# A change to a kernel

A Trainium2 kernel in raw Bass. Each change is traced through the code before it is run; then its result is given, and at the end why.

## The inputs

From the reference program:

~~~python
kernel_name = 'mk_macaron_d2_jaxref_r8_3f34ee'
~~~

The reference program's inputs, by name, type and shape:

~~~text
L0_attn_X: float32 [8, 256, 128]
L0_attn_Wq: float32 [128, 1024]
L0_attn_Wk: float32 [128, 256]
L0_attn_Wv: float32 [128, 256]
L0_attn_Wo: float32 [1024, 128]
L0_ffn_Wg: float32 [128, 8]
L0_ffn_bg: float32 [8]
L0_ffn_W0: float32 [8, 128, 512]
L0_ffn_b0: float32 [8, 512]
L0_ffn_W1: float32 [8, 128, 512]
L0_ffn_b1: float32 [8, 512]
L0_ffn_W2: float32 [8, 512, 128]
L0_ffn_b2: float32 [8, 128]
L1_attn_w: float32 [128]
L1_attn_u: float32 [128]
L1_attn_rk: float32 [128]
L1_attn_rv: float32 [128]
L1_attn_rr: float32 [128]
L1_attn_crk: float32 [128]
L1_attn_crr: float32 [128]
L1_attn_Wk: float32 [128, 128]
L1_attn_Wv: float32 [128, 128]
L1_attn_Wr: float32 [128, 128]
L1_attn_Wck: float32 [512, 128]
L1_attn_Wcv: float32 [128, 512]
L1_attn_Wcr: float32 [128, 128]
L1_attn_ln1_g: float32 [128]
L1_attn_ln1_b: float32 [128]
L1_attn_ln2_g: float32 [128]
L1_attn_ln2_b: float32 [128]
L1_ffn_W1: float32 [8, 128, 512]
L1_ffn_b1: float32 [8, 512]
L1_ffn_W2: float32 [8, 512, 128]
L1_ffn_b2: float32 [8, 128]
L1_ffn_gate_W: float32 [128, 8]
L1_ffn_shared_W: float32 [128, 128]
L1_ffn_shared_b: float32 [128]
L1_ffn_gamma: float32 [128]
L1_ffn_beta: float32 [128]
~~~

## The kernel

This version passes the check below. Parts that the changes do not touch are left out, as marked.

~~~python
import concourse.bass as bass
from concourse import mybir
from contextlib import ExitStack
F32 = mybir.dt.float32
R32 = mybir.dt.float32r
U32 = mybir.dt.uint32
I32 = mybir.dt.int32
ALU = mybir.AluOpType
ACT = mybir.ActivationFunctionType
AX = mybir.AxisListType
P = 128
B, T, D = 8, 256, 128
NT = B * T // P
NBLK = 4
# ... lines 15 to 17 left out
HC = 4
EPS = 1e-5
TS = P
HALVES = 2
HT = NT // HALVES
HB = NBLK // HALVES
HTILE = (2 * HT * P + E * (TS - 1)) // TS
NTILE = HALVES * HTILE
WSLOTS, XSLOTS, YSLOTS, AHEAD, LAG = 5, 6, 4, 4, 3
FIRST_OFF = HT * E
# ... lines 28 to 30 left out
GLU_COLS = 3 * 512 + 2 * HC + 1
MLP_COLS = 2 * 512 + HC + 1
HD, KVH = 64, 4
QW, SINK, WK = 29, 4, 60
QB = -(-T // QW)
KEYS = SINK + WK
ROWS = 4 * QW
LEFT = WK - QW
XAW = LEFT + QB * QW
# ... lines 40 to 43 left out
QCOL, KCOL, VCOL, OCOL = 0, 1024, 1280, 1536
# ... lines 45 to 49 left out
class Moe:
    def __init__(self, name, gated):
        self.name, self.gated = name, gated
        self.ups = 2 if gated else 1
        self.cols = GLU_COLS if gated else MLP_COLS
        self.wcols = (self.ups + 1) * 512
        self.bias_lin = self.wcols
        self.bias_act = self.wcols + HC * (self.ups - 1)
        self.bias_out = self.bias_act + HC
        self.combine_scale = 0.5 if gated else 1.0
        self.func = ACT.Silu if gated else ACT.Gelu
def signals_of_one_use(kind, what):
    if kind in ("glu", "mlp"):
        if what in ("_logits", "_incl", "_offs", "_offs_read", "_te", "_pos", "_gap", "_tanh"):
            return HALVES
        if what in ("_xs0", "_xs1"):
            return 16 * 2 * HT
        if what.startswith("_y_in"):
            return 16 * 2 * TPB
        if what == "_act":
            return HC * NTILE
    return NBLK
OF_ONE_KIND = ("_act", "_shared", "_shared_act", "_out_var", "_out_rstd")
class Stage:
    def __init__(self, kind, use, moe_use):
        self.kind, self.use, self.moe_use = kind, use, moe_use
    def tile(self, j):
        return NTILE * self.moe_use + j
    def half(self, h):
        return HALVES * self.moe_use + h
    def shared(self, what):
        return self.kind in ("glu", "mlp") and what not in OF_ONE_KIND
    def __add__(self, what):
        return ("moe" if self.shared(what) else self.kind) + what
# ... lines 84 to 92 stand in the diff
                  attn_pack, rwkv_pack, rwkv_cols, out, stages=("glu", "attn", "glu", "mlp", "rwkv", "mlp")):
    ctx = ExitStack()
    with ctx:
        def sb(name, shape, dt=F32):
            return ctx.enter_context(nc.sbuf_tensor(name, shape, dt))
        sems = {}
        def sem(name):
            if name not in sems:
                sems[name] = ctx.enter_context(nc.semaphore(name))
            return sems[name]
        x_tok = sb("x_tok", [P, NT, D])
        ident = sb("ident", [P, P])
        one = sb("one", [P, 1])
        neghalf = sb("neghalf", [P, TPB])
        stats = sb("stats", [P, 5, TPB, 6])
        meanvar = sb("meanvar", [P, 5, TPB, 2])
        var_eps = sb("var_eps", [P, 5, TPB])
        rstd = sb("rstd", [P, 5, TPB])
        var2 = sb("var2", [P, 2, 2, TPB])
        rstd2 = sb("rstd2", [P, 2, 2, TPB])
        mix_cols = sb("mix_cols", [P, N_COLS])
        one_minus = sb("one_minus", [P, 5])
        half_u = sb("half_u", [P, 1])
        xn_tok = sb("xn_tok", [P, 2, TPB, D])
        xs_dram = [nc.dram_tensor(f"xs_rows{h}", [HTILE * TS, D], F32) for h in range(HALVES)]
        ys_dram = [nc.dram_tensor(f"ys_rows{h}", [HTILE * TS, D], F32) for h in range(HALVES)]
        v_rows = nc.dram_tensor("v_rows", [2 * NBLK * 2 * XAW, 256], F32)
# ... lines 120 to 125 left out
        not_first = sb("not_first", [P, E, HT])
# ... lines 127 to 133 left out
        logits = sb("logits", [P, E, HT])
        top = sb("top", [P, 2, HT])
        first8 = sb("first8", [P, 2, HT])
        pick = sb("pick", [P, E, HT])
        chosen = sb("chosen", [P, 2, E, HT])
        incl = sb("incl", [P, E, HT])
        rank = sb("rank", [P, E, HT])
        place2 = sb("place2", [P, 2, E, HT])
# ... lines 142 to 148 left out
        pos = sb("pos", [P, 2, HT])
        pos_i = sb("pos_i", [P, HALVES, 2 * HT], U32)
        gap = sb("gap", [P, HALVES, HT])
        tanh_gap = sb("tanh_gap", [P, HALVES, HT])
        w_tok = sb("w_tok", [P, 2, HT])
# ... lines 154 to 172 left out
        q_sb, k_sb, v_sb, xa_h, xa_l, kd, vd, y_sb, scores, probs, probsT, rowmax, rowsum, rowinv, wo_T = shared_place(
# ... lines 174 to 176 left out
            ("kd", [P, 2, 2, XAW], F32), ("vd", [P, 2, TPB, 2, 2, HD], F32), ("y_sb", [P, 2, 8, QPAD], F32),
# ... lines 178 to 181 left out
        attn_raw, zero_rows = sh_flat[:, 0:OCOL], sh_flat[:, OCOL:OCOL + 256]
        def overlapped(x):
            first = x[:, :, 0:WK]
            return bass.AP(first.tensor, first.offset, [list(first.ap[0]), list(first.ap[1]), [QW, QB], [1, WK]])
        (kf, vf, rf, t1, t2, mm, ss, aa, qf, zf, xa, xb_f, xin, relu, kc, sig, outs) = shared_place(
            ("kf", [P, B, T], F32), ("vf", [P, B, T], F32), ("rf", [P, B, T], F32), ("t1", [P, B, T], F32),
            ("t2", [P, B, T], F32), ("mm", [P, B, T + 1], F32), ("ss", [P, B, T + 1], F32), ("aa", [P, B, T + 1], F32),
            ("qf", [P, B, T], F32), ("zf", [P, B, T], F32), ("xa", [P, 2, 2, T + 1], F32), ("xb", [P, 2, 2, T + 1], F32),
            ("xin", [P, NT, D], F32), ("relu", [P, 2, BC], F32), ("kc", [P, 4, BC], F32), ("sig", [P, 2, BC], F32),
            ("outs", [P, 2, BC], F32))
        order = [(Stage(kind, stages[:n].count(kind), sum(k in ("glu", "mlp") for k in stages[:n])), kind)
                 for n, kind in enumerate(stages)]
        def prepared(n):
            return n > 0 and order[n][1] == "rwkv" and order[n - 1][1] == "mlp"
        def feeds(n):
            return n + 1 < len(order) and prepared(n + 1)
        def is_moe(n):
            return 0 <= n < len(order) and order[n][1] in ("glu", "mlp")
        def x_done(n):
            return sem(order[n][0] + "_x_done")
        def x_at(n, blocks):
            return order[n][0].at("_x_done", blocks)
        def wait_x(engine, n, blocks):
            if n >= 0:
                engine.wait_ge(x_done(n), x_at(n, blocks))
            else:
                for b in range(blocks):
                    engine.wait_ge(sem(f"x_in{b}"), 16)
        def loop_done(engine, n):
            if is_moe(n):
                engine.wait_ge(sem(order[n][0] + "_yo"), order[n][0].tile(NTILE))
            else:
                wait_x(engine, n, NBLK)
        def entry_bank(n, h):
# ... lines 216 to 228 stand in the diff
            ins.then_inc(sem("dve_chain"), 1)
            nc.vector.wait_ge(sem("dve_chain"), chain[0])
        block = ctx.enter_context(nc.Block())
        def rstd_pool(pool, st, name, n, slot=0):
            pool.wait_ge(sem(st + (name + "_var")), st.at(name + "_var", n + 1))
            pool.tensor_tensor(rstd[:, slot, :], var_eps[:, slot, :], neghalf[:, :], ALU.pow).then_inc(
                sem(st + (name + "_rstd")), 1)
        def three(pe, dst, w_h, w_l, v_h, v_l, start=True, stop=True):
            nc.tensor.matmul(dst, w_h, v_h, start=start, stop=False)
            nc.tensor.matmul(dst, w_h, v_l, start=False, stop=False)
            return nc.tensor.matmul(dst, w_l, v_h, start=False, stop=stop)
        def moments(v, st, name, src, slot=0):
            for t in range(TPB):
                ins = nc.vector.bn_stats(stats[:, slot, t, :], src(t))
            link(ins)
            for t in range(TPB):
                ins = nc.vector.bn_aggr(meanvar[:, slot, t, :], stats[:, slot, t, :])
            link(ins)
            nc.vector.tensor_scalar_add(var_eps[:, slot, :], meanvar[:, slot, :, 1], EPS).then_inc(
                sem(st + (name + "_var")), 1)
        def normalise(v, st, name, src, n, slot=0, dst=None):
            v.wait_ge(sem(st + (name + "_rstd")), st.at(name + "_rstd", n + 1))
            dst = dst or (lambda t: xn_tok[:, slot, t, :])
            for t in range(TPB):
# ... lines 253 to 255 left out
        def layernorm(v, st, name, src, n, dst=None):
# ... lines 257 to 261 left out
        def tile_weights(sp, st, m, j):
            g = st.tile(j)
            slot, h = g % WSLOTS, j // HTILE
            pack = glu_pack if m.gated else mlp_pack
            if j % HTILE == 0:
                sp.wait_ge(sem(st + "_te"), st.at("_te", h + 1))
            if g >= WSLOTS:
                sp.wait_ge(sem(st + "_ysb"), g - WSLOTS + 1)
            e = sp.value_load(te_i[0:1, h, j % HTILE:j % HTILE + 1], min_val=0, max_val=E - 1)
            sp.dma_start(wt[:, slot, 0:m.cols], pack[:, bass.ds(e * m.cols, m.cols)]).then_inc(
                sem(f"w_in{slot}"), 16)
        def tile_rows_in(sp, st, j):
            g = st.tile(j)
            slot, h = g % XSLOTS, j // HTILE
            if j % HTILE == 0:
                sp.wait_ge(sem(st + f"_xs{h}"), st.at(f"_xs{h}", 16 * 2 * HT))
            if g >= XSLOTS:
                sp.wait_ge(sem(st + "_gT"), g - XSLOTS + 1)
            at = j % HTILE * TS
            sp.dma_start(xg[:, slot, :], xs_dram[h].ap()[at:at + TS, :]).then_inc(sem(f"xg_in{slot}"), 16)
        def tile_rows_out(sp, st, j):
            g = st.tile(j)
            at = j % HTILE * TS
            sp.wait_ge(sem(st + "_yo"), g + 1)
            sp.dma_start(ys_dram[j // HTILE].ap()[at:at + TS, :], yo[:, g % YSLOTS, :]).then_inc(
# ... lines 287 to 298 stand in the diff
            if n and order[n - 1][1] == "attn":
                before = order[n - 1][0]
                sp.wait_ge(sem(before + "_y"), before.at("_y", NBLK * QB))
            if n and order[n - 1][1] == "rwkv":
                before = order[n - 1][0]
# ... lines 304 to 311 stand in the diff
                if j + AHEAD < NTILE:
                    tile_rows_in(sp, st, j + AHEAD)
# ... lines 314 to 321 stand in the diff
            if u == 0:
                pool.wait_ge(sem(st + "_pos"), st.at("_pos", h + 1))
            pool.indirect_dma_start(
                out=xs_dram[h].ap()[:, :], out_offset=bass.IndirectOffsetOnAxis(ap=pos_i[:, h, u:u + 1], axis=0),
                in_=xm_tok[:, HT * h + t, :], in_offset=None, bounds_check=HTILE * TS - 1, oob_is_err=False).then_inc(
                sem(st + f"_xs{h}"), 16)
        def token_gather(pool, n, h, u):
            st = order[n][0]
            t, k = divmod(u, 2)
            if u == 0:
                last = st.tile(HTILE * (h + 1)) - 1
                for slot in range(YSLOTS):
                    pool.wait_ge(sem(f"ys_out{slot}"), 16 * len(range(slot, last + 1, YSLOTS)))
                pool.wait_ge(sem(st + "_xs1"), st.at("_xs1", 16 * 2 * HT))
                if h == 1 and is_moe(n + 1):
                    pool.wait_ge(sem(order[n + 1][0] + "_xs0"), order[n + 1][0].at("_xs0", 16 * 2 * HT))
            pool.indirect_dma_start(
                out=y_in[:, k, t, :], out_offset=None, in_=ys_dram[h].ap()[:, :],
                in_offset=bass.IndirectOffsetOnAxis(ap=pos_i[:, h, k * HT + t:k * HT + t + 1], axis=0)).then_inc(
                sem(st + f"_y_in{HB * h + t // TPB}"), 16)
        def attn_weights(pool):
            pool.wait_ge(sem("attn_in"), 16)
            for c in range(OCOL // 512):
                cols = slice(c * 512, (c + 1) * 512)
                pool.tensor_tensor(ah[:, cols], attn_raw[:, cols], one[:, :].broadcast_to([P, 512]),
                                   ALU.mult).then_inc(sem("attn_w_ready"), 1)
                pool.wait_ge(sem("attn_w_ready"), 2 * c + 1)
                pool.tensor_tensor(al[:, cols], attn_raw[:, cols], ah[:, cols].bitcast(F32),
# ... lines 350 to 379 stand in the diff
                b = HB * h + i
                yield from until(place, at[i])
                act.wait_ge(sem(st + "_xT"), st.at("_xT", b + 1))
                act.activation(xT_sb[h][:, i, :], entry_bank(n, h)[:, :], ACT.Copy).then_inc(sem(st + "_xT_sb"), 1)
        def shares_act(act, n, h):
            st = order[n][0]
            act.wait_ge(sem(st + "_gap"), st.at("_gap", h + 1))
            act.activation(tanh_gap[:, h, :], gap[:, h, :], ACT.Tanh, scale=0.5).then_inc(sem(st + "_tanh"), 1)
        def shared_act(act, st, b):
            act.wait_ge(sem(st + "_shared"), st.at("_shared", b + 1))
            act.activation(sh_tok[:, TPB * b:TPB * (b + 1), :], banks[7][:, :].rearrange("p (t d) -> p t d", d=D),
                           ACT.Gelu).then_inc(sem(st + "_shared_act"), 1)
        def behind_act(act, n, st, m, place):
            p = pace(n)
            if not m.gated:
                for b in range(HB):
                    yield from until(place, p.shared[b] + 1)
                    shared_act(act, st, b)
            yield from entry_act(act, n, 1, place, [x + 1 for x in p.entry_b[0:2]])
            if not m.gated:
                for b in range(HB, NBLK):
                    yield from until(place, p.shared[b] + 1)
                    shared_act(act, st, b)
            if is_moe(n + 1):
                yield from entry_act(act, n + 1, 0, place, [x + 1 for x in p.entry_a[0:2]])
        def moe_act(act, n, st, m):
# ... lines 406 to 409 left out
            def tile_in(j):
# ... lines 411 to 414 left out
                if g >= 2:
                    act.wait_ge(sem(st + "_up"), HC * (g - 1))
                act.activation(xt[:, g % 2, :], XT, ACT.Copy).then_inc(sem(st + "_xt"), 1)
            def chunk(j, c):
                g = st.tile(j)
                k = HC * g + c
                act.wait_ge(sem(st + "_up"), k + 1)
# ... lines 422 to 430 left out
            def tile_out(j):
                g = st.tile(j)
                act.wait_ge(sem(st + "_dn"), HC * (g + 1))
# ... lines 434 to 440 left out
            for j in range(NTILE):
                for c in range(HC):
                    place[0] = HC * j + c
                    chunk(j, c)
                    if c == 1 and j + 1 < NTILE:
# ... lines 446 to 449 left out
            tile_out(NTILE - 1)
# ... lines 451 to 453 left out
            if is_moe(n + 1) or n + 1 == len(order):
                shares_act(act, n, 1)
            if is_moe(n + 1):
                shares_act(act, n + 1, 0)
        def entry_pe(pe, n, h, place, at):
# ... lines 459 to 485 left out
            nc.tensor.matmul(bank[:, OFFS], tri[:, :], incl[:, :, HT - 1], start=True, stop=True)
            nc.tensor.matmul(bank[:, TOTS], ones_sq[:, :], incl[:, :, HT - 1], start=True, stop=True).then_inc(
                sem(st + "_offs"), 1)
        def shared_pe(pe, st, b):
# ... lines 490 to 494 left out
            nc.tensor.matmul(banks[7][:, :], ones_sq[0:1, :], shared_row[0:1, :].unsqueeze(1).broadcast_to([1, TPB, D]),
# ... lines 496 to 500 left out
        def behind_pe(pe, n, st, m, place):
            p = pace(n)
            if not m.gated:
                for b in range(HB):
                    yield from until(place, p.shared[b])
                    shared_pe(pe, st, b)
            yield from entry_pe(pe, n, 1, place, p.entry_b)
            if not m.gated:
                for b in range(HB, NBLK):
                    yield from until(place, p.shared[b])
                    shared_pe(pe, st, b)
            if is_moe(n + 1):
                yield from entry_pe(pe, n + 1, 0, place, p.entry_a)
        def moe_pe(pe, n, st, m):
# ... lines 515 to 520 left out
            elif order[n - 1][1] == "rwkv":
                before = order[n - 1][0]
                pe.wait_ge(sem(before + "_sig"), before.at("_sig", NBLK))
                pe.wait_ge(sem(before + "_relu"), before.at("_relu", HC * NBLK))
# ... lines 525 to 536 left out
            def up(j, c):
                g = st.tile(j)
                k, slot = HC * g + c, g % WSLOTS
# ... lines 540 to 548 left out
                nc.tensor.matmul(banks[c][:, 0:TS], wt[:, slot, o:o + P], xt[:, g % 2, :],
                                 start=True, stop=True).then_inc(sem(st + "_up"), 1)
            def down(q):
                j, c = divmod(q, HC)
                g = st.tile(j)
                pe.wait_ge(sem(st + "_hid"), HC * g + c + 1)
# ... lines 555 to 557 left out
                nc.tensor.matmul(YD[g % 2], wt[:, g % WSLOTS, o:o + P], hid[:, c, :],
                                 start=c == 0, stop=c == HC - 1).then_inc(sem(st + "_dn"), 1)
            def tile_out(j):
                g = st.tile(j)
                pe.wait_ge(sem(st + "_ysb"), g + 1)
                pe.wait_ge(sem(st + "_xt"), min(g + 3, st.tile(NTILE)))
# ... lines 564 to 569 left out
            for j in range(NTILE):
                for c in range(HC):
                    place[0] = HC * j + c
                    up(j, c)
                    if HC * j + c >= LAG:
                        down(HC * j + c - LAG)
                    if c == 1 and j + 1 < NTILE:
                        tile_in(j + 1)
                    if c == HC - 1 and j:
                        tile_out(j - 1)
                    next(behind, None)
            for q in range(HC * NTILE - LAG, HC * NTILE):
                down(q)
            tile_out(NTILE - 1)
# ... lines 584 to 586 left out
        def constants(v):
# ... lines 588 to 595 left out
            link(nc.vector.tensor_scalar_add(row_at[:, 1:2], row_at[:, 0:1], float(LEFT)))
# ... lines 597 to 601 left out
            for q in range(2):
                link(nc.vector.tensor_scalar(seen[:, q, :], key_at[:, :], float(SINK + LEFT - QW * q), None, ALU.is_ge))
# ... lines 604 to 641 left out
        def route(v, n, h, place, at):
            st, kind = order[n]
            bank = entry_bank(n, h)
            wide, flip = [P, E, HT], "p e t -> p t e"
            def by_token(x):
                return x.unsqueeze(1).broadcast_to(wide)
            weights8 = w8[:, :].unsqueeze(2).broadcast_to(wide)
            yield from until(place, at[0])
            v.wait_ge(sem(st + "_logits"), st.at("_logits", h + 1))
            lg = bank[:, 0:HT * E].rearrange("p (t e) -> p e t", e=E)
            if kind == "glu":
                link(nc.vector.tensor_tensor(logits[:, :, :], lg, gate_bias[:, :].unsqueeze(2).broadcast_to(wide),
# ... lines 654 to 690 left out
            nc.vector.tensor_tensor(te_cmp[0:1, :, :], tile_at[0:1, 0:HTILE].unsqueeze(2).broadcast_to(grid),
                                    upto[0:1, :].unsqueeze(1).broadcast_to(grid), ALU.is_ge)
# ... lines 693 to 695 left out
            link(nc.vector.tensor_tensor(rank[:, :, :], rank[:, :, :], room[:, :].unsqueeze(2).broadcast_to(wide),
# ... lines 697 to 728 left out
        def exit_shared(v, n, b):
# ... lines 730 to 734 left out
            link(nc.vector.tensor_tensor(x_tok[:, tb, :], x_tok[:, tb, :],
                                         half_beta[:, :].unsqueeze(1).broadcast_to([P, TPB, D]), ALU.add))
# ... lines 737 to 753 left out
        def exit_norm(v, n, b):
# ... lines 755 to 766 left out
            link(nc.vector.tensor_tensor(sh_tok[:, tb, :], sh_tok[:, tb, :],
                                         half_gamma[:, :].unsqueeze(1).broadcast_to(spread), ALU.mult))
# ... lines 769 to 806 left out
        def behind_dve(v, n, st, m, place):
            p = pace(n)
            yield from until(place, p.start)
            yield from crossing_dve(v, n, 1, place, p.exit_b if is_moe(n - 1) else None, p.route_b)
            if n == 0:
                yield from constants(v)
            if is_moe(n + 1):
                yield from crossing_dve(v, n + 1, 0, place, p.exit_a, p.route_a)
            else:
                yield from leaving_dve(v, n, 0, place, p.exit_a)
# ... lines 817 to 820 left out
        def moe_dve(v, n, st, m):
# ... lines 822 to 824 left out
            def tile_in(j):
# ... lines 826 to 829 left out
                if g >= 2:
                    v.wait_ge(sem(st + "_up"), HC * (g - 1))
                nc.vector.tensor_copy(xt[:, g % 2, :], XT).then_inc(sem(st + "_xt"), 1)
            def chunk(j, c):
# ... lines 834 to 836 left out
                k = HC * g + c
                v.wait_ge(sem(st + "_act"), st.at("_act", HC * j + c + 1))
# ... lines 839 to 850 left out
            behind = behind_dve(v, n, st, m, place)
            tile_in(0)
            for j in range(NTILE):
                for c in range(HC):
                    place[0] = HC * j + c
                    if c == HC - 1 and j:
                        tile_out(j - 1)
                    chunk(j, c)
                    if c == 1 and j + 1 < NTILE:
                        tile_in(j + 1)
                    next(behind, None)
            tile_out(NTILE - 1)
            place[0] = LATE
            for _ in behind:
                pass
            if n + 1 == len(order):
                for _ in leaving_dve(v, n, 1, [LATE], (0, 0, 0)):
                    pass
        def attn_items(i):
            return ((), (), ("V0", "V1"), ("K0", "K1"), ("Q0", "Q1"), ("Q2", "Q3"), ("Q4", "Q5"), ("Q6",), ("Q7",))
        ITEMS = [x for slot in attn_items(0) for x in slot]
        NI = len(ITEMS)
        def evacuated(number, by_dve):
            whole, rest = divmod(number, NI)
# ... lines 875 to 892 stand in the diff
                    for h in range(2):
                        at = ((h * NBLK + i) * 2 + s) * XAW + LEFT
                        sp.dma_start(bass.AP(v_rows, at * 256, [[256, P], [P * 256, 2], [1, 256]]),
                                     vd[:, h, 2 * s:2 * s + 2, :, :, :].rearrange("p t a h d -> p t (a h d)")).then_inc(
                            sem(st + "_v_out"), 16)
                sp.wait_ge(sem(st + "_v_out"), st.at("_v_out", 64 * (i + 1)))
                if i >= 2:
                    sp.wait_ge(sem(st + "_y"), st.at("_y", QB * (i - 1)))
                for s in range(2):
                    for h in range(2):
                        sp.dma_start(v_sb[HD * h:HD * h + SINK, i % 2, s, :, :, :].rearrange("p q a c -> p q (a c)"),
                                     v_windows(i, s, h, LEFT, QB, SINK, 0)).then_inc(sem(st + f"_v_in{i % 2}0"), 16)
                for g in range(QB // VG):
                    for s in range(2):
                        for h in range(2):
                            sp.dma_start(
                                v_sb[HD * h + SINK:HD * h + HD, i % 2, s, VG * g:VG * g + VG, :, :].rearrange(
                                    "p q a c -> p q (a c)"),
                                v_windows(i, s, h, QW * VG * g, VG, WK, QW)).then_inc(sem(st + f"_v_in{i % 2}{g}"), 16)
        def attn_pool(pool, n, st, m):
            rstd_pool(pool, st, "_in", 0)
            loop_done(pool, n - 1)
            last = T - QW * (QB - 1)
            for x in (kd[:, :, :, 0:LEFT], kd[:, :, :, LEFT + T:XAW], vd[:, 0, :, :, 1, :], vd[:, 1, :, :, 0, :],
                      q_sb[:, 0, QB - 1, :, :, last:QW], q_sb[:, 1, QB - 1, :, :, last:QW],
                      q_sb[:, 0, 2 * QB - 1, :, :, last:QW], q_sb[:, 1, 2 * QB - 1, :, :, last:QW]):
# ... lines 919 to 925 stand in the diff
                pool.tensor_tensor(pr, pr, rowinv[0:ROWS, u % 4, :].unsqueeze(2).broadcast_to([ROWS, 8, KEYS]),
                                   ALU.mult).then_inc(sem(st + "_probs"), 1)
            for i in range(NBLK):
                for q in range(QB):
                    u = QB * i + q
                    if q == 0 and i + 1 < NBLK:
# ... lines 932 to 946 stand in the diff
                act.wait_ge(sem(st + "_xT"), st.at("_xT", i + 1))
                if i:
                    act.wait_ge(sem(st + "_proj"), st.at("_proj", NI * i))
                act.activation(xa_h[:, :], banks[7][:, :], ACT.Copy).then_inc(sem(st + "_xh"), 1)
            def project(i, item):
                number = NI * i + ITEMS.index(item)
                kind, j = item[0], int(item[1])
                if kind == "K":
                    return
                act.wait_ge(sem(st + "_proj"), st.at("_proj", number + 1))
                bank = banks[5 + number % 2]
                if kind == "Q":
                    own = q_sb[:, i % 2, :, j // 4, j % 4, :].rearrange("p (s q) w -> p s q w", s=2)
                    tok = bank[:, :].rearrange("p (s t) -> p s t", s=2)
                    whole, rest = (QB - 1) * QW, T - (QB - 1) * QW
                    act.activation(own[:, :, 0:QB - 1, :], tok[:, :, 0:whole].rearrange("p s (q w) -> p s q w", w=QW),
                                   ACT.Copy, scale=HD ** -0.5)
                    ins = act.activation(own[:, :, QB - 1, 0:rest], tok[:, :, whole:T], ACT.Copy, scale=HD ** -0.5)
                else:
                    view = bank[:, :].rearrange("p (t a h d) -> p t a h d", t=2, a=2, h=2)
                    if i:
                        act.wait_ge(sem(st + "_v_out"), st.at("_v_out", 64 * i))
                    for h in range(2):
                        ins = act.activation(vd[:, h, 2 * j:2 * j + 2, :, h, :], view[:, :, :, h, :], ACT.Copy)
# ... lines 971 to 995 left out
            if is_moe(n - 1):
                shares_act(act, n - 1, 1)
            behind = entry_act(act, n + 1, 0, place, ATTN_ENTRY[0:2]) if is_moe(n + 1) else iter(())
# ... lines 999 to 1002 left out
            for i in range(NBLK):
                for q in range(QB):
# ... lines 1005 to 1021 left out
                    if is_moe(n + 1) and u == ATTN_SHARES:
                        shares_act(act, n + 1, 0)
            turned(PAIRS - 2)
            mixed(PAIRS - 3)
            turned(PAIRS - 1)
            mixed(PAIRS - 2)
            mixed(PAIRS - 1)
            leave(NBLK - 1)
        def attn_pe(pe, n, st, m):
# ... lines 1031 to 1039 left out
            def project(i, item):
# ... lines 1041 to 1053 left out
                else:
                    first = (QCOL if kind == "Q" else KCOL) + j * P
                    c = slice(first, first + P)
                    ins = three(pe, bank[:, :], ah[:, c], al[:, c], xa_h[:, :], xa_l[:, :])
                ins.then_inc(sem(st + "_proj"), 1)
            def score(u):
# ... lines 1060 to 1066 left out
                nc.tensor.matmul(bank[:, :], ident_r[:, :], mask[:, min(q, 2), :].unsqueeze(1).broadcast_to([P, 8, KEYS]),
# ... lines 1068 to 1099 left out
            def leave(i):
# ... lines 1101 to 1104 left out
                if i == 2 and is_moe(n + 1):
                    pe.wait_ge(sem(order[n + 1][0] + "_offs_read"), order[n + 1][0].half(0) + 1)
                for j in range(8):
                    ins = nc.tensor.matmul(banks[7][:, :], wo_raw[:, j * P:(j + 1) * P],
                                           y_sb[:, :, j, 0:T], start=j == 0, stop=j == 7)
# ... lines 1110 to 1115 left out
            behind = entry_pe(pe, n + 1, 0, place, ATTN_ENTRY) if is_moe(n + 1) else iter(())
# ... lines 1117 to 1142 left out
            turn(PAIRS - 2)
            mix(PAIRS - 3)
            turn(PAIRS - 1)
            mix(PAIRS - 2)
            mix(PAIRS - 1)
            leave(NBLK - 1)
        def attn_dve(v, n, st, m):
# ... lines 1150 to 1160 left out
            def project(i, item):
# ... lines 1162 to 1165 left out
                v.wait_ge(sem(st + "_proj"), st.at("_proj", number + 1))
                nc.vector.tensor_copy(kd[:, j, :, LEFT:LEFT + T],
                                      banks[5 + number % 2][:, :].rearrange("p (s t) -> p s t", s=2)).then_inc(
                    sem(st + "_proj_dve"), 1)
            def key_windows(i, p2):
# ... lines 1171 to 1173 left out
                for h in range(2):
# ... lines 1175 to 1177 left out
                    nc.vector.tensor_copy(own[:, :, :, 0:SINK],
                                          dense[:, :, LEFT:LEFT + SINK].unsqueeze(2).broadcast_to([HD, 2, QB, SINK]))
# ... lines 1180 to 1184 left out
            def centre(u):
# ... lines 1186 to 1190 left out
                nc.vector.tensor_tensor(scores[0:ROWS, u % 2, :, :], sc,
                                        rowmax[0:ROWS, u % 2, :].unsqueeze(2).broadcast_to(wide),
# ... lines 1193 to 1206 left out
            def behind_attn():
                if is_moe(n - 1):
                    yield from leaving_dve(v, n - 1, 1, place, ATTN_EXIT)
                if is_moe(n + 1):
# ... lines 1211 to 1219 left out
            def beside(u, part):
# ... lines 1221 to 1232 left out
            for i in range(NBLK):
                for q in range(QB):
                    u = QB * i + q
                    centre(u)
                    beside(u, 0)
# ... lines 1238 to 1243 left out
                    beside(u, 1)
# ... lines 1245 to 1251 left out
                    beside(u, 2)
                    if q == 3 and i:
                        leave(i - 1)
                    beside(u, 3)
            place[0] = LATE
            for _ in behind:
                pass
            sums(PAIRS - 1)
            leave(NBLK - 1)
        def rwkv_raw(sp):
            sp.dma_start(mix_w[:, 0, :], rwkv_pack[:, 0:CVW]).then_inc(sem("rwkv_in"), 16)
            sp.dma_start(cv_w[:, :], rwkv_pack[:, CVW:RWKV_COLS]).then_inc(sem("rwkv_in"), 16)
        def rwkv_weight(i):
            nc.vector.wait_ge(sem("rwkv_in"), 32)
            if i < 10:
                later_side, j = divmod(i, 5)
                lo, hi = ((KW, VW), (VW, RW), (RW, CKW), (CKW, CRW), (CRW, CVW))[j]
                scale = mix_cols[:, C_RK + j:C_RK + j + 1] if later_side else one_minus[:, j:j + 1]
                ins = nc.vector.tensor_scalar_mul(mix_w[:, 1 - later_side, lo:hi], mix_w[:, 0, lo:hi], scale)
            else:
                ins = nc.vector.tensor_scalar_mul(cv_w[:, :], cv_w[:, :], 0.5)
            ins.then_inc(sem("rwkv_w_ready"), 1)
        def rwkv_sp(sp, n, st, m):
            if not prepared(n):
                loop_done(sp, n - 1)
                rwkv_raw(sp)
        def seqs(b):
            return slice(2 * b, 2 * b + 2)
        def two(ap):
            return ap.rearrange("p (s t) -> p s t", s=2)
# ... lines 1282 to 1288 stand in the diff
                                   neghalf[:, :].unsqueeze(1).broadcast_to([P, 2, TPB]), ALU.pow).then_inc(
                    sem(st + "_in_rstd"), 1)
            def residual(b):
                pool.wait_ge(sem(st + "_in_rstd"), st.at("_in_rstd", b + 1))
                for t in range(TPB):
                    ins = pool.tensor_scalar(xin[:, TPB * b + t, :], x_tok[:, TPB * b + t, :], meanvar[:, b % 2, t, 0:1],
                                             rstd2[:, b % 2, 0, t:t + 1], ALU.subtract, ALU.mult)
                ins.then_inc(sem(st + "_xin"), 1)
            def sum_and_difference(b):
                pool.wait_ge(sem(st + "_aa"), st.at("_aa", b + 1))
                pool.tensor_tensor(zf[:, seqs(b), :], vf[:, seqs(b), :], aa[:, seqs(b), 0:T], ALU.subtract)
                pool.tensor_tensor(vf[:, seqs(b), :], vf[:, seqs(b), :], aa[:, seqs(b), 0:T], ALU.add).then_inc(
                    sem(st + "_va"), 1)
            def second_power(b):
                rstd_pool(pool, st, "_ln2", b, 2)
            def outer_residual(b):
                pool.wait_ge(sem(st + "_x1"), st.at("_x1", b + 1))
                xb, x1 = x_tok[:, TPB * b:TPB * (b + 1), :], xin[:, TPB * b:TPB * (b + 1), :]
                pool.tensor_tensor(xb, xb, x1, ALU.add).then_inc(sem(st + "_x_x1"), 1)
            first_powers(0)
            for x, value in ((xa[:, :, :, 0:1], 0.0), (xb_f[:, :, :, 0:1], 0.0), (mm[:, :, 0:1], NEG_INF),
                             (ss[:, :, 0:1], 1.0), (aa[:, :, 0:1], 0.0)):
                pool.memset(x, value).then_inc(sem(st + "_pad"), 1)
            residual(0)
# ... lines 1313 to 1319 left out
            if is_moe(n + 1):
                entry_pool(pool, n + 1, 0)
        def rwkv_act(act, n, st, m):
            if is_moe(n - 1):
                shares_act(act, n - 1, 1)
            turns = entry_act(act, n + 1, 0, [LATE], (0, 0)) if is_moe(n + 1) else iter(())
            def enter(b):
# ... lines 1327 to 1329 left out
                act.activation(xa[:, b % 2, :, 1:T + 1], two(banks[6][:, :]), ACT.Identity, scale=mix_cols[:, C_G1:C_G1 + 1],
# ... lines 1331 to 1340 left out
            def log_sum(b):
                act.wait_ge(sem(st + "_ss"), st.at("_ss", b + 1))
                act.activation(qf[:, seqs(b), :], ss[:, seqs(b), 0:T], ACT.Ln).then_inc(sem(st + "_ln_ss"), 1)
# ... lines 1344 to 1350 left out
            def second(b):
                act.wait_ge(sem(st + "_xbT"), st.at("_xbT", b + 1))
                if b >= 2:
                    act.wait_ge(sem(st + "_ck"), st.at("_ck", HC * (b - 1)))
                act.activation(xb_f[:, b % 2, :, 1:T + 1], two(banks[6][:, :]), ACT.Identity,
                               scale=mix_cols[:, C_G2:C_G2 + 1], bias=mix_cols[:, C_B2:C_B2 + 1]).then_inc(
                    sem(st + "_xb"), 1)
            def squares(b, c):
                k = HC * b + c
# ... lines 1360 to 1432 left out
            if is_moe(n + 1):
                shares_act(act, n + 1, 0)
        def rwkv_pe(pe, n, st, m):
            def shifted(dst, cols, x):
                nc.tensor.matmul(dst, mix_w[:, 0, cols], x[:, :, 1:T + 1], start=True, stop=False)
                return nc.tensor.matmul(dst, mix_w[:, 1, cols], x[:, :, 0:T], start=False, stop=True)
# ... lines 1439 to 1466 left out
            def up(b, c):
                k = HC * b + c
# ... lines 1469 to 1485 left out
            def down(b, c):
                k = HC * b + c
# ... lines 1488 to 1490 left out
                for t in range(TPB):
                    ins = nc.tensor.matmul(banks[5][:, t * P:(t + 1) * P], kc[:, k % 4, t * P:(t + 1) * P],
                                           cv_w[:, c * P:(c + 1) * P], start=c == 0 and t == 0,
                                           stop=c == HC - 1 and t == TPB - 1)
# ... lines 1495 to 1530 left out
            if is_moe(n + 1):
# ... lines 1532 to 1534 left out
        def rwkv_dve(v, n, st, m):
            w_cols = mix_cols[:, C_W:C_W + 1].broadcast_to([P, T])
# ... lines 1537 to 1562 left out
            def peaks(b):
# ... lines 1564 to 1566 left out
                for s in range(2 * b, 2 * b + 2):
                    ins = nc.vector.tensor_tensor_scan(mm[:, s, 1:T + 1], kf[:, s, :], w_cols, NEG_INF, ALU.max, ALU.add)
                link(ins)
                link(nc.vector.tensor_tensor(kf[:, seqs(b), :], kf[:, seqs(b), :], mm[:, seqs(b), 0:T], ALU.subtract))
                clips(b)
            def sums(b):
                v.wait_ge(sem(st + "_decay0"), st.at("_decay0", b + 1))
                for s in range(2 * b, 2 * b + 2):
                    ins = nc.vector.tensor_tensor_scan(ss[:, s, 1:T + 1], t1[:, s, :], t2[:, s, :], 1.0, ALU.mult, ALU.add)
# ... lines 1576 to 1580 left out
            def mixes(b):
# ... lines 1582 to 1584 left out
                for s in range(2 * b, 2 * b + 2):
                    ins = nc.vector.tensor_tensor_scan(aa[:, s, 1:T + 1], t1[:, s, :], t2[:, s, :], 0.0, ALU.mult, ALU.add)
# ... lines 1587 to 1608 left out
            def leave(b):
                v.wait_ge(sem(st + "_cv"), st.at("_cv", HC * (b + 1)))
# ... lines 1611 to 1621 left out
            if is_moe(n - 1):
# ... lines 1623 to 1664 left out
            if is_moe(n + 1):
# ... lines 1666 to 1673 left out
        def _(sp):
# ... lines 1675 to 1681 left out
            sp.dma_start(gate_bias[:, :], glu_gate_b.broadcast_to([P, E])).then_inc(sem("gate_in"), 16)
# ... lines 1683 to 1686 left out
            for h in range(HALVES):
                sp.dma_start(xs_dram[h].ap().rearrange("(p t) d -> p t d", p=P),
                             zero_rows[:, 0:D].unsqueeze(1).broadcast_to([P, HTILE, D])).then_inc(sem(f"xs_zero{h}"), 16)
# ... lines 1690 to 1692 left out
            sp.dma_start(half_gamma[:, :], mlp_rows[0:1, :].broadcast_to([P, D])).then_inc(sem("small_in"), 16)
            sp.dma_start(half_beta[:, :], mlp_rows[1:2, :].broadcast_to([P, D])).then_inc(sem("small_in"), 16)
# ... lines 1695 to 1697 left out
            if not is_moe(0):
                zero_values(sp)
# ... lines 1700 to 1707 left out
        def _(pool):
# ... lines 1709 to 1729 left out
            if not is_moe(0):
# ... lines 1731 to 1743 left out
        def _(v):
            nc.vector.memset(zero_rows, 0.0).then_inc(sem("zero_rows_set"), 1)
# ... lines 1746 to 1748 left out
            if not is_moe(0):
# ... lines 1750 to 1753 left out
def _layout(i):
# ... lines 1755 to 1757 left out
    def col(v):
        return v.reshape(-1, 128).T
    def pack(ups, down, biases):
        per = []
        for e in range(E):
            down_e = down[e].reshape(HC, 128, 128).transpose(1, 0, 2).reshape(128, 512)
# ... lines 1764 to 1767 left out
    shared = np.concatenate([a("L1_ffn_shared_W"), col(a("L1_ffn_shared_b"))], axis=1)
# ... lines 1769 to 1771 left out
    cv = a("L1_attn_Wcv").T.reshape(HC, 128, 128).transpose(1, 0, 2).reshape(128, 512)
    rwkv = np.concatenate([a("L1_attn_Wk").T, a("L1_attn_Wv").T, a("L1_attn_Wr").T, a("L1_attn_Wck").T,
                           a("L1_attn_Wcr").T, cv], axis=1)
# ... lines 1775 to 1777 left out
    return {
        "x_in": a("L0_attn_X"), "glu_pack": glu, "glu_gate": a("L0_ffn_Wg"), "glu_gate_b": a("L0_ffn_bg")[None, :],
        "mlp_pack": mlp, "mlp_gate": a("L1_ffn_gate_W"), "mlp_shared": shared, "mlp_rows": rows,
        "attn_pack": attn, "rwkv_pack": rwkv, "rwkv_cols": cols,
    }
def kernel(**inputs):
# ... lines 1784 to 1789 left out
    args.append(nc.dram_tensor("out", (B, T, D), F32, kind="ExternalOutput").ap())
    build_program(nc, *args)
    return run_bass_kernel_spmd(nc, [arrays], core_ids=[0]).results[0]["out"]
~~~

## The check

Each version is built for the chip and then run in the instruction-level simulator with its race detector on. The run must end, and the outputs must be finite and agree with the reference within bounds. A version can fail by a data race, a semaphore race, a deadlock, NaN or inf, wrong values, a read of memory that it has not written, or a refusal by the build. The simulator fills memory that was never written with NaN and refuses most reads of bytes that still belong to an earlier tile. The race detector takes semaphore waits and drains, with what follows from them, as order. Queue order serves between TensorE's matmuls and transposes, except in the row-tile case below; on another engine it does not order a compute instruction's write after an earlier compute instruction's read, whatever the distance. It also counts as data races, when nothing orders them, two engines on one PSUM bank and 32-partition quadrant, reads included; two matmuls from different row tiles of one tiling mode into one bank and quadrant; and two Pool instructions in which different Q7 cores both read or both write the same 16 partitions, the cores being counted from each operand's start partition. A wait on an engine's compute instruction covers its earlier compute instructions. Most reads of SBUF or PSUM bytes last written under another tensor's name are refused, padding included.

## Change 1, to the kernel above

~~~diff
--- before.py
+++ after.py
@@ -84,9 +84,11 @@
     def at(self, what, value):
         return value + (self.moe_use if self.shared(what) else self.use) * signals_of_one_use(self.kind, what)
 class Pace:
-    def __init__(self, start, entry_b, route_b, exit_a, exit_b=None, entry_a=None, route_a=None, shared=None):
+    def __init__(self, start, entry_b, route_b, exit_a, exit_b=None, entry_a=None, route_a=None, shared=None,
+                 gather_b=None, scatter_b=None, gather_a=None, scatter_a=None):
         self.start, self.entry_b, self.route_b, self.exit_a, self.exit_b = start, entry_b, route_b, exit_a, exit_b
         self.entry_a, self.route_a, self.shared = entry_a, route_a, shared
+        self.gather_b, self.scatter_b, self.gather_a, self.scatter_a = gather_b, scatter_b, gather_a, scatter_a
 def later(value):
     return not isinstance(value, int) or value > 0
 def build_program(nc, x_in, glu_pack, glu_gate, glu_gate_b, mlp_pack, mlp_gate, mlp_shared, mlp_rows,
@@ -216,13 +218,17 @@
             return banks[0] if h == 0 and n and order[n - 1][1] == "rwkv" else banks[7]
         def pace(n):
             if order[n][1] == "glu" and not is_moe(n + 1):
-                return Pace(2, (15, 18, 21, 33), (22, 34), (112, 116, 130))
+                return Pace(2, (15, 18, 21, 33), (22, 34), (116, 120, 136),
+                            scatter_b=(44, 2), gather_a=(98, 2))
             if order[n][1] == "glu":
-                return Pace(2, (15, 18, 21, 33), (22, 34), (110, 114, 127),
-                            entry_a=(145, 148, 151, 163), route_a=(152, 164))
+                return Pace(2, (15, 18, 21, 33), (22, 34), (112, 114, 129),
+                            entry_a=(145, 148, 151, 163), route_a=(152, 164),
+                            scatter_b=(44, 2), gather_a=(97, 2), scatter_a=(170, 2))
             if is_moe(n - 1):
-                return Pace(0, (53, 57, 61, 76), (63, 78), (112, 120, 138), exit_b=(12, 16, 34), shared=(4, 9, 100, 106))
-            return Pace(10, (27, 31, 35, 50), (37, 52), (112, 120, 138), shared=(4, 9, 100, 106))
+                return Pace(0, (53, 57, 61, 74), (62, 76), (118, 124, 148), exit_b=(12, 20, 38), shared=(4, 9, 100, 106),
+                            gather_b=(1, 2), scatter_b=(80, 2), gather_a=(98, 3))
+            return Pace(10, (27, 31, 35, 50), (37, 52), (118, 124, 148), shared=(4, 9, 100, 106),
+                        scatter_b=(60, 2), gather_a=(98, 3))
         chain, last = [0], [None]
         def link(ins):
             chain[0] += 1
@@ -287,12 +293,11 @@
                 sem(f"ys_out{g % YSLOTS}"), 16)
         def zero_values(sp):
             sp.wait_ge(sem("zero_rows_set"), 1)
-            for h in range(2):
-                for first, count in ((0, LEFT), (LEFT + T, XAW - LEFT - T)):
-                    each = 2 * NBLK
-                    sp.dma_start(bass.AP(v_rows, (h * each * XAW + first) * 256, [[256, count], [XAW * 256, each], [1, 256]]),
-                                 zero_rows[0:count, :].unsqueeze(1).broadcast_to([count, each, 256])).then_inc(
-                        sem("v_zero"), 16)
+            runs = 2 * NBLK * 2
+            for first, count in ((0, LEFT), (LEFT + T, XAW - LEFT - T)):
+                sp.dma_start(bass.AP(v_rows, first * 256, [[XAW * 256, runs], [256, count], [1, 256]]),
+                             zero_rows[0:runs, :].unsqueeze(1).broadcast_to([runs, count, 256])).then_inc(
+                    sem("v_zero"), 16)
         def moe_sp(sp, n, st, m):
             if feeds(n):
                 rwkv_raw(sp)
@@ -304,8 +309,6 @@
                 sp.wait_ge(sem(before + "_z"), before.at("_z", NBLK))
             for j in range(WSLOTS):
                 tile_weights(sp, st, m, j)
-            if n == 0:
-                zero_values(sp)
             for j in range(AHEAD):
                 tile_rows_in(sp, st, j)
             for j in range(NTILE):
@@ -314,8 +317,10 @@
                 tile_rows_out(sp, st, j)
                 if j + WSLOTS < NTILE:
                     tile_weights(sp, st, m, j + WSLOTS)
+                if n == 0 and j == 3:
+                    zero_values(sp)
                 if n == 0 and j == HTILE:
-                    sp.wait_ge(sem("v_zero"), 16 * 4)
+                    sp.wait_ge(sem("v_zero"), 16 * 2)
         def token_scatter(pool, n, h, u):
             st = order[n][0]
             k, t = divmod(u, HT)
@@ -350,30 +355,42 @@
                                    ALU.subtract).then_inc(sem("attn_w_ready"), 1)
         def entry_power(pool, n, b):
             rstd_pool(pool, order[n][0], "_in", b, 3 + b % 2)
-        def entry_pool(pool, n, h):
+        def step_in(pool, n, place):
+            if 0 < place <= HC * NTILE:
+                pool.wait_ge(sem(order[n][0] + "_up"), HC * order[n][0].tile(0) + place)
+        def entry_pool(pool, n, h, beside=None, first=0, each=0):
             for b in range(HB * h, HB * h + HB):
                 entry_power(pool, n, b)
             for u in range(2 * HT):
+                if beside is not None:
+                    step_in(pool, beside, first + each * u)
                 token_scatter(pool, n, h, u)
-        def exit_pool(pool, n, h):
+        def exit_pool(pool, n, h, beside, first, each):
             for u in range(2 * HT):
+                step_in(pool, beside, first + each * u)
                 token_gather(pool, n, h, u)
+        def exit_powers(pool, n, h):
             if order[n][1] == "mlp":
                 for b in range(HB * h, HB * h + HB):
                     rstd_pool(pool, order[n][0], "_out", b, 3 + b % 2)
         def moe_pool(pool, n, st, m):
+            p = pace(n)
             if n == 0:
                 entry_pool(pool, 0, 0)
             if is_moe(n - 1):
-                exit_pool(pool, n - 1, 1)
-            entry_pool(pool, n, 1)
+                exit_pool(pool, n - 1, 1, n, *p.gather_b)
+                exit_powers(pool, n - 1, 1)
+            entry_pool(pool, n, 1, n, *p.scatter_b)
             if n == 0:
                 attn_weights(pool)
-            exit_pool(pool, n, 0)
+            exit_pool(pool, n, 0, n, *p.gather_a)
+            exit_powers(pool, n, 0)
             if is_moe(n + 1):
-                entry_pool(pool, n + 1, 0)
+                entry_pool(pool, n + 1, 0, n, *p.scatter_a)
             if n + 1 == len(order):
-                exit_pool(pool, n, 1)
+                for u in range(2 * HT):
+                    token_gather(pool, n, 1, u)
+                exit_powers(pool, n, 1)
         def entry_act(act, n, h, place, at):
             st = order[n][0]
             for i in range(HB):
@@ -875,18 +892,18 @@
             mine = [x[0] == "K" if by_dve else x[0] != "K" for x in ITEMS]
             return whole * sum(mine) + sum(mine[:rest])
         PAIRS = NBLK * QB
-        ATTN_EXIT = (6, 10, 22)
+        ATTN_EXIT = (2, 3, 20)
         ATTN_NORMS = (4 * 16, 4 * 22)
         ATTN_POWERS = (17, 23)
         ATTN_ENTRY = (22, 24, 25, 28)
         ATTN_ROUTE = (4 * 26 + 1, 4 * 29 + 1)
-        ATTN_SHARES, ATTN_SCATTER = 31, 32
+        ATTN_SHARES, ATTN_SCATTER = 31, 31
         VG = 3
         def v_windows(i, s, h, first, count, width, step):
             at = ((h * NBLK + i) * 2 + s) * XAW + first
             return bass.AP(v_rows, at * 256, [[256, width], [step * 256, count], [1, 256]])
         def attn_sp(sp, n, st, m):
-            sp.wait_ge(sem("v_zero"), 16 * 4)
+            sp.wait_ge(sem("v_zero"), 16 * 2)
             for i in range(NBLK):
                 sp.wait_ge(sem(st + "_proj_act"), evacuated(NI * i + 2, False))
                 for s in range(2):
@@ -919,7 +936,9 @@
                 pool.memset(x, 0.0).then_inc(sem(st + "_pad"), 1)
             pool.wait_ge(sem(st + "_pad"), PADS)
             if is_moe(n - 1):
-                exit_pool(pool, n - 1, 1)
+                for u in range(HT):
+                    pool.wait_ge(sem(st + "_proj"), st.at("_proj", u + 1))
+                    token_gather(pool, n - 1, 1, u)
             def normal(u):
                 pool.wait_ge(sem(st + "_rowinv"), st.at("_rowinv", u + 1))
                 pr = probs[0:ROWS, u % 4, :, :]
@@ -932,15 +951,18 @@
                         rstd_pool(pool, st, "_in", i + 1)
                     if u:
                         normal(u - 1)
+                    if is_moe(n - 1) and 2 * u < HT:
+                        for e in range(2):
+                            token_gather(pool, n - 1, 1, HT + 2 * u + e)
                     if is_moe(n + 1):
                         if u in ATTN_POWERS:
                             entry_power(pool, n + 1, ATTN_POWERS.index(u))
                         if u >= ATTN_SCATTER:
-                            for e in range(4 * (u - ATTN_SCATTER), 4 * (u - ATTN_SCATTER) + 4):
+                            for e in range(3 * (u - ATTN_SCATTER), 3 * (u - ATTN_SCATTER) + 3):
                                 token_scatter(pool, n + 1, 0, e)
             normal(PAIRS - 1)
             if is_moe(n + 1):
-                for e in range(4 * (PAIRS - ATTN_SCATTER), 2 * HT):
+                for e in range(3 * (PAIRS - ATTN_SCATTER), 2 * HT):
                     token_scatter(pool, n + 1, 0, e)
         def attn_act(act, n, st, m):
             def enter(i):
@@ -1282,7 +1304,9 @@
         def rwkv_pool(pool, n, st, m):
             loop_done(pool, n - 1)
             if is_moe(n - 1):
-                exit_pool(pool, n - 1, 1)
+                for u in range(2 * HT):
+                    token_gather(pool, n - 1, 1, u)
+                exit_powers(pool, n - 1, 1)
             def first_powers(b):
                 pool.wait_ge(sem(st + "_in_var"), st.at("_in_var", b + 1))
                 pool.tensor_tensor(rstd2[:, b % 2, :, :], var2[:, b % 2, :, :],
~~~

### Trace

1. The diff, hunk by hunk.
 - `Pace`: four new pairs, `gather_b`, `scatter_b`, `gather_a`, `scatter_a`.
 - `pace(n)`: new exit, entry and route places, plus the pairs.
 - `zero_values`: two DMAs into `v_rows` instead of four, from 16 rows of `zero_rows`; `v_zero` totals 32.
 - `moe_sp`: `zero_values` moves to `j == 3`; the wait at `j == HTILE` becomes `16 * 2`.
 - Pool: new `step_in` waits on `_up`; `entry_pool` and `exit_pool` take a pace; `exit_powers` is split off; `moe_pool` passes the pairs.
 - Attention constants: `ATTN_EXIT`, `ATTN_SCATTER`; the `v_zero` wait in `attn_sp`.
 - `attn_pool`: gathers are spread over `_proj` and the first pairs; scatters go three per pair.
 - `rwkv_pool`: the gather loop is written out, then `exit_powers`.

2. Constants. NT = 8*256/128 = 16, HT = 8, and one half has 2*HT = 16 scatters and 16 gathers. `QB` = 9, `LEFT` = 31, `XAW` = 31+261 = 292. The line of E is left out. `w8[:, :].unsqueeze(2).broadcast_to(wide)` with `wide = [P, E, HT]`, and the name `w8`, fit E = 8. Then HTILE = (2048+8*127)//128 = 3064//128 = 23, NTILE = 46, and one use has 184 `_up` signals. The places fit: the last route place is 164, and gathers of half 0 begin at 97 or 98, just past 4*23 = 92.

3. Do the pairs exist wherever they are unpacked? Stages are glu, attn, glu, mlp, rwkv, mlp. n=0 takes the first branch and uses scatter_b and gather_a. n=2 takes the second and uses scatter_a too. n=3 takes the third with gather_b. n=5 takes the fourth, without gather_b or scatter_a, and neither is used there. No `*None` occurs.

4. Does `zero_values` cover the same rows? Before, h chose runs 0..7 or 8..15, each at `XAW` rows. Now 16 runs start at row `first`, with 31 and then 5 rows each: run 15 ends its last part at 15*292+291 = 4671, and the tensor has 4672 rows. The source's partitions come from dim 0 (16 rows), and the broadcast has step 0 in a source, which the Trainium skill allows. The memset of `zero_rows` is waited for through `zero_rows_set`. Two DMAs give 32, matching both printed waits. The later issue at j=3 still stands before the wait at j=23. This closes.

5. Does `step_in` count on the right base? `_up` is shared between MoE kinds. `HC * tile(0)` = 184*moe_use, and PE increments once per `up(j, c)`, so place p is met after p of this use's ups. Only PE increments it and nothing printed clears it. `place <= HC * NTILE` keeps 184 as the largest. For scatter_a (170,2), u=7 waits for 184 and u=8 (186) skips the wait. The counts are sound.

6. Could a scatter of half 1 wait for an up that itself needs that scatter? Rows of tile 23 come from `xs_dram[1]`, and `tile_rows_in` has at j=23 `sp.wait_ge(sem(st + "_xs1"), st.at("_xs1", 16 * 2 * HT))`. That is 256 for this use: all sixteen scatters. Ups of tiles 0..22 number 92; up 93 needs tile 23.
 - n=0 and n=2, (44,2): u=0 waits for 44, u=7 for 58, u=15 for 74. All are below 92.
 - n=5, (60,2): 60, 74, 90. u=15 is met in tile 22, whose rows (issued at j=18) and weights (issued at j=17) precede the SP block at j=19.
 - n=3, (80,2): u=0 waits for 80, u=6 for 92, u=7 for 94, u=15 for 110. u=6 passes after the last up of tile 22; u=7 asks for two ups of tile 23.

7. Following n=3. moe_use is 2, so the base of `_up` is 368. Pool stands at u=7 with `_up` >= 462, having issued seven scatters: `_xs1` stands at 512+112 and cannot reach 512+256. SP at j=19 calls `tile_rows_in(23)` and waits there; the DMA into `xg` for tile 23 is never issued. The body of PE's `tile_in` is left out, but the matmul reads `xt`, filled from the transposed rows of `xg`, so tile 23 cannot enter. `_up` can reach at most 368+92 = 460.

8. Can anything else raise `_xs1` or `_up`? Only `token_scatter` with h=1 increments `_xs1`, and it is called for this stage only from `entry_pool(pool, n, 1, n, *p.scatter_b)`. `_up` is raised only in `up(j, c)`. Pool runs that list in order, so no later call helps. Did the half boundary lie later than 110? That would take HTILE >= 28, so E >= 13, against the E = 8 of step 2 and against gathers tuned to start at 97. The cycle stands.

9. Gathers. gather_a in n=3: 98+3*7 = 119 and 98+45 = 143; these depend on `ys_out` of tiles 0..22 and on `_xs1`, and stand behind the stuck list anyway. For n=0, 98..128 against exit places 120 and 136; for n=2, 97..127 against 114 and 129. These fit one combine per block at the second and third places. The bodies that wait for `_out_rstd` and `_in_rstd` are left out, so whether DVE asks for a power before the last paced gather cannot be settled here.

10. Attention. Gathers u=0..7 wait for `_proj` 1..8 of the first block's twelve items. The remaining eight come at u=0..3, against the exit at place 20, which is pair 5 if four places make a pair. Scatters: pairs 31..35 take e=0..14, then e=15 after the loop, sixteen in all. `_pos` is waited for at e=0, after route place 117. Each `y_in` slot is written once per half as before, and `loop_done` still stands ahead. `rwkv_pool` keeps its order. No fault is seen here.

11. Weighing. The riskiest places are the Pool waits on `_up`. For n=0, 2 and 5 they stay at or below 92. For n=3 the eighth scatter waits for 94 ups while tile 23 waits for all sixteen scatters, on every schedule. Stages before n=3 show no earlier failure in the printed lines. The forecast is that the run stops in the first mlp stage, with Pool, SP and PE waiting on each other.

Verdict before the run: it deadlocks (chance of passing: 6 in 100).

### Result

The version deadlocked.

~~~text
DeadlockException: Deadlock detected!
simulate(): machine quiescent with 5 timeline(s) still parked — deadlock:
  Core 0: PE waits for SP, SP waits for PL, PL waits for PE.
  Core 0: PE is stuck at I-13169 (EventSemaphore, just before kernel.py:553): xg_in1 (Sem119) is 304 and must be >= 320. SP I-2361 (DMACopy, kernel.py:287) would add 16, but comes 1 instruction after I-2360, where SP is stuck; 11 more instructions would add to it.
  Core 0: SP is stuck at I-2360 (EventSemaphore, just before kernel.py:287): moe_xs1 (Sem132) is 608 and must be >= 768. PL I-4403 (DMACopy, kernel.py:329) would add 16, but comes 1 instruction after I-4402, where PL is stuck; 25 more instructions would add to it.
  Core 0: PL is stuck at I-4402 (RegisterMove, just before kernel.py:329): moe_up (Sem154) is 458 and must be >= 460. PE I-13172 (Matmult, kernel.py:566) would add 1, but comes 2 instructions after I-13169, where PE is stuck; 277 more instructions would add to it.
  Core 0: DVE is stuck at I-18215 (EventSemaphore, just before kernel.py:849): moe_gT (Sem128) is 115 and must be >= 116. PE I-13170 (Matmult, kernel.py:553) would add 1, but comes 1 instruction after I-13169, where PE is stuck; 68 more instructions would add to it.
  Core 0: ACT is stuck at I-7338 (EventSemaphore, just before kernel.py:445): moe_up (Sem154) is 458 and must be >= 459. PE I-13172 (Matmult, kernel.py:566) would add 1, but comes 2 instructions after I-13169, where PE is stuck; 277 more instructions would add to it.
~~~

## Trying a fix

Steps 6 to 8 found this cycle. `moe_xs1` 608 is 512 + 6*16: Pool stops at u=6, `_up` 460 = 368 + 92. PE enters tile 23 after only 22*4 + 2 = 90 ups, hence 458. Sixteen scatters must fit by place 90; `(74, 1)` ends at 89.

~~~diff
--- before.py
+++ after.py
@@ -227,5 +227,5 @@
             if is_moe(n - 1):
                 return Pace(0, (53, 57, 61, 74), (62, 76), (118, 124, 148), exit_b=(12, 20, 38), shared=(4, 9, 100, 106),
-                            gather_b=(1, 2), scatter_b=(80, 2), gather_a=(98, 3))
+                            gather_b=(1, 2), scatter_b=(74, 1), gather_a=(98, 3))
             return Pace(10, (27, 31, 35, 50), (37, 52), (118, 124, 148), shared=(4, 9, 100, 106),
                         scatter_b=(60, 2), gather_a=(98, 3))
~~~

The waits now run from 368 + 74 to 368 + 89, below the 458 that PE reached, so `_xs1` can reach 768. `_pos` still guards the first scatter, and the last stage's place 90 just fits. The remaining risk is hidden: both mlp stages ask for `_out_rstd` only after gathers paced to 143, and the left-out DVE lines may wait for it earlier. Passing is still the likelier outcome. Chance of passing: 73 in 100.

The patched version passed the check.

The run confirms the cure: every half-1 scatter of that stage is now allowed before PE needs tile 23; no chip ran it. The last stage's place 90 passed unchanged, without slack. Given up are the spacing of two ups per scatter and the later start. "both mlp stages ask for `_out_rstd`" is wrong: DVE waits for it, Pool raises it after the gathers. The doubt about left-out DVE lines did not materialise.

## Why change 1 failed

The deciding rule is in the code: a half-1 scatter may wait for at most 90 ups of its use, because `moe_pe` calls `tile_in(j + 1)` at `c == 1`, inside tile 22, and tile 23's rows need all sixteen scatters. Before the change, `entry_pool` had no `step_in`; the only wait in `token_scatter` was the one for `_pos`, so no scatter asked for a count of `_up`.

A chip would hang too: the three engines wait on semaphores in a closed cycle, which the Trainium skill on debugging hangs names as an unsatisfiable set of waits.

The trace in hindsight. The forecast was right. Steps 6 to 8 decided it by setting the scatter places against the tile 23 load.

Step 6, "u=6 passes after the last up of tile 22", is false: u=6 needs 92, but PE stops at 90, inside `tile_in(23)`.

Step 7, "Pool stands at u=7 with `_up` >= 462, having issued seven scatters", is false: it stands at u=6, needs 460 and has issued six, so 512+96 and not "512+112". "`_up` can reach at most 368+92 = 460" is false: 458.

Step 11, "the eighth scatter waits for 94 ups", gives that scatter's threshold correctly but names the wrong place of the stop: Pool never reaches the eighth. Its "at or below 92" for n=0, 2 and 5 holds for the half-1 scatters alone; `gather_a` and `scatter_a` go higher.

Step 2 inferred E, whose line is left out, from other lines; `xg_in1` at 320 fits NTILE = 46. Step 9's doubt about unseen waits is settled by the patched version, which passed and keeps the gather paces.

To carry over. When DMA issues are paced by another engine's progress counter, compute the last threshold of every stage and compare it with the highest count that engine reaches before it needs those DMAs, including any prefetch of the next tile inside the current one.
